# A change to a kernel

A Trainium2 kernel in raw Bass. Each change is traced through the code before it is run; then its result is given, and at the end why.

## The inputs

From the reference program:

~~~python
kernel_name = 'mk_decoder_postln_d1_seqx_r8_7aa371'
~~~

The reference program's inputs, by name, type and shape:

~~~text
x: float32 [2, 256, 256]
ctx_512: float32 [2, 512, 64]
L0_attn_Wq_down: float32 [64, 256]
L0_attn_bq_down: float32 [64]
L0_attn_Wkv_down: float32 [64, 256]
L0_attn_bkv_down: float32 [64]
L0_attn_Wq_up: float32 [128, 64]
L0_attn_bq_up: float32 [128]
L0_attn_Wk_up: float32 [128, 64]
L0_attn_bk_up: float32 [128]
L0_attn_Wv_up: float32 [256, 64]
L0_attn_bv_up: float32 [256]
L0_attn_Wo: float32 [256, 256]
L0_attn_bo: float32 [256]
L0_xattn_Wq: float32 [2048, 256]
L0_xattn_w_kc_q: float32 [16, 128, 192]
L0_xattn_w_kc_kv: float32 [16, 128, 64]
L0_xattn_W_qr: float32 [16, 192, 64]
L0_xattn_W_kr: float32 [16, 64, 64]
L0_xattn_Wo: float32 [256, 2048]
L0_ffn_gate: float32 [8, 256]
L0_ffn_expert_bias: float32 [8]
L0_ffn_w1: float32 [8, 128, 256]
L0_ffn_w2: float32 [8, 256, 128]
L0_ffn_w3: float32 [8, 128, 256]
L0_ffn_shared_w1: float32 [128, 256]
L0_ffn_shared_w2: float32 [256, 128]
L0_ffn_shared_w3: float32 [128, 256]
~~~

## The kernel

This version passes the check below. Parts that the changes do not touch are left out, as marked.

~~~python
from contextlib import ExitStack
import concourse.bass as bass
from concourse import mybir
F32 = mybir.dt.float32
F32R = mybir.dt.float32r
BF16 = mybir.dt.bfloat16
ACT = mybir.ActivationFunctionType
ALU = mybir.AluOpType
AX = mybir.AxisListType
P = 128
D = 256
T = 512
NT = T // P
SEQ = 256
NH = 16
HD = 16
NQUAD = NH // 4
NPAIR = NH // 2
LK = 512
DC = 64
NKC = LK // P
NE = 8
EPS = 1e-5
KROWS = 3 * HD
NUNIT = 2 * NPAIR
NGRP = 2 * NQUAD
ALAG = 2
PK = 776
# ... lines 29 to 34 stand in the diff
    with stack:
        def sb(name, shape, dt=F32, scope=stack):
            return scope.enter_context(nc.sbuf_tensor(name, shape, dt))
        def sem(name):
            return stack.enter_context(nc.semaphore(name))
        cx = ExitStack()
        lat = sb("lat", [P, T], scope=cx)
        rtmp = sb("rtmp", [P, 2, 2, T], scope=cx)
        pk = sb("pk", [P, PK], scope=cx)
        spread_f = sb("spread_f", [P, 4 * P], scope=cx)
# ... lines 45 to 51 stand in the diff
        own_rows = sb("own_rows", [4, 2])
        x_nat = sb("x_nat", [P, NT, D])
        x1 = sb("x1", [P, NT, D])
        x1T = sb("x1T", [P, 2, T])
        xT = x1T
        M_sb = sb("M_sb", [P, 2, NPAIR, P])
        U_sb = sb("U_sb", [P, NPAIR, D])
        kv_dup = sb("kv_dup", [P, 2 * NKC, 2, DC])
        KA = sb("KA", [P, 2 * LK], F32R)
        KB = sb("KB", [DC + 4, 2 * LK], F32R)
        resid = sb("resid", [P, NT, D])
        stats = sb("stats", [P, NT, 6])
        mv = sb("mv", [P, 3, NT, 2])
        rstd = sb("rstd", [P, 3, NT, 2])
        sh = sb("sh", [P, SH])
        sw13T = sh[:, 0:512].rearrange("p (w c h) -> p w c h", w=2, c=2)
        sw2T = sh[:, 512:768]
        gateT = sh[:, 768:784].rearrange("p (c e) -> p c e", c=2)
        ebias = sh[:, 784:792]
# ... lines 71 to 100 left out
        KS = sb("KS", [P, NPAIR, T], F32R, scope=early)
        wE = sb("wE", [P, NPAIR, P + 192], scope=early)
        wcT = sb("wcT", [96, NH, 2, P], scope=early)
        wq = sb("wq", [P, NH, D], scope=early)
        kv_scope = ExitStack()
        kvp = sb("kvp", [P, 2 * NKC + NKC + NKC, DC], scope=kv_scope)
        kv_tmp = sb("kv_tmp", [P, 2 * NKC, DC], scope=kv_scope)
        kv_scope.close()
        wu = sb("wu", [P, NH, D + DC], scope=early)
        early.close()
        kv_raw, kvc_sb, kvs_sb = kvp[:, 0:8], kvp[:, 8:12], kvp[:, 12:16]
        late = ExitStack()
        ctxn = sb("ctxn", [P, NPAIR, T], scope=late)
        x2 = sb("x2", [P, NT, D], scope=late)
# ... lines 115 to 121 stand in the diff
        before = sb("before", [P, NE, NE], scope=late)
        gexp = sb("gexp", [P, NT, NE], scope=late)
        gsc = sb("gsc", [P, 4, NT, NE], scope=late)
        cmp = sb("cmp", [P, NT, NE, 2, NE], scope=late)
        w13T = sb("w13T", [P, NE, 2, 2, P], BF16, scope=late)
        w2T = sb("w2T", [P, NE, D], BF16, scope=late)
        sb("behind_moe", [P, 4416 - 3072], scope=late)
        QA = sb("QA", [P, NQ, 2, SEQ], F32R, scope=late)
        QB = sb("QB", [DC + 4, NQ, 2, SEQ], F32R, scope=late)
        xmneg = sb("xmneg", [P, 4, 2, 2], scope=late)
        xmhi = sb("xmhi", [P, 4, 2, 2], F32R, scope=late)
        xmsplit = sb("xmsplit", [P, 4, 2, 2, 2], scope=late)
        psums = sb("psums", [P, 2, 512], scope=late)
        xrcp = sb("xrcp", [P, 2, SEQ], scope=late)
        late.close()
        ps = stack.enter_context(nc.psum_tensor("ps", [P, 8, 512], F32))
# ... lines 138 to 150 left out
        consts = sem("consts")
# ... lines 152 to 198 left out
        r_sb = [sem(f"r_sb{k}") for k in range(3)]
        st_sb = [sem(f"st_sb{k}") for k in range(3)]
# ... lines 201 to 217 left out
        xexp_sb = sem("xexp_sb")
# ... lines 219 to 223 left out
        ctxn_sb = sem("ctxn_sb")
        const2 = sem("const2")
# ... lines 226 to 234 stand in the diff
        down_done = sem("down_done")
        stored = sem("stored")
        block = stack.enter_context(nc.Block())
        @block.sync
        def _(sp):
# ... lines 240 to 249 left out
            sp.dma_start(bv_row[:], bv_up.rearrange("(a n) -> a n", a=1).broadcast_to([P, D])).then_inc(ld_bv, 16)
# ... lines 251 to 254 left out
            sp.dma_start(bo_row[:], bo.rearrange("(a n) -> a n", a=1).broadcast_to([P, D])).then_inc(ld_bo, 16)
# ... lines 256 to 265 left out
            sp.wait_ge(stored, 16 * NT)
        @block.gpsimd
        def _(pool):
            g = nc.gpsimd
            pool.dma_start(kvp[:], kv_in).then_inc(ld_kv, 16)
            g.memset(ident[:], 0.0).then_inc(consts, 1)
            pool.wait_ge(consts, 1)
            g.affine_select(out=ident[:], in_=ident[:], pattern=[[-1, P]], compare_op=ALU.not_equal, fill=1.0,
                            base=0, channel_multiplier=1).then_inc(consts, 1)
            g.memset(ones64[:], 1.0).then_inc(consts, 1)
            g.memset(eps_col[:], EPS).then_inc(consts, 1)
            g.memset(mhalf[:], -0.5).then_inc(consts, 1)
            g.memset(own_rows[:], 1.0).then_inc(mask_set, 1)
            pool.wait_ge(mask_set, 1)
            g.affine_select(out=own_rows[:], in_=own_rows[:], pattern=[[-2, 2]], compare_op=ALU.is_ge, fill=0.0,
                            base=0, channel_multiplier=1).then_inc(mask_set, 1)
# ... lines 282 to 288 stand in the diff
            g.memset(V1[:], 0.0).then_inc(v_init, 1)
            pool.wait_ge(v_init, 1)
            g.memset(V1[:, :, :, HD:HD + 1], 1.0).then_inc(v_init, 1)
            pool.wait_ge(ld_rope, 16)
            for kq in range(2):
                pool.wait_ge(half_sb, kq + 1)
                g.tensor_tensor(rtmp[:, kq, 1, :].rearrange("p (b t) -> p b t", b=2), dense[:, kq, 0, :].rearrange("p (b t) -> p b t", b=2),
                                rope[:, 0:1, :].broadcast_to([P, 2, SEQ]), ALU.mult).then_inc(rot_cos, 1)
            pool.wait_ge(ld_kv, 16)
            for b in range(2):
                bs = slice(NKC * b, NKC * b + NKC)
                H = DC // 2
                g.tensor_tensor(kv_tmp[:, bs, 0:H], kv_raw[:, bs, H:DC], kvs_sb[:, :, 0:H], ALU.mult).then_inc(kv_rot, 1)
                g.tensor_tensor(kv_tmp[:, bs, H:DC], kv_raw[:, bs, 0:H], kvs_sb[:, :, H:DC], ALU.mult).then_inc(kv_rot, 1)
                g.tensor_tensor(kv_dup[:, bs, 0, :], kv_raw[:, bs, :], kvc_sb[:], ALU.mult).then_inc(kv_rot, 1)
                pool.wait_ge(kv_rot, 5 * b + 3)
                g.tensor_tensor(kv_dup[:, bs, 0, :], kv_dup[:, bs, 0, :], kv_tmp[:, bs, :], ALU.add).then_inc(kv_rot, 1)
# ... lines 306 to 312 stand in the diff
            pool.wait_ge(ld_bo, 16)
            pool.wait_ge(ld_xn, 16)
            for t in range(NT):
                g.tensor_tensor(x_nat[:, t, :], x_nat[:, t, :], bo_row[:], ALU.add).then_inc(xbo, 1)
            def reciprocal_root(k, t):
                pool.wait_ge(mv_sb[k], t + 1)
# ... lines 319 to 325 stand in the diff
            pool.wait_ge(U_out, NPAIR // 2)
            def blank_maxima(n):
                pool.wait_ge(q_ps, n + 1)
                g.memset(QB[DC:DC + 4, n % NQ, :, :].bitcast(F32), 0.0).then_inc(qzero, 1)
# ... lines 330 to 335 stand in the diff
            g.memset(before[:], 1.0).then_inc(const2, 1)
            pool.wait_ge(const2, 1)
            g.affine_select(out=before[:], in_=before[:], pattern=[[1, NE], [-1, NE]], compare_op=ALU.is_gt, fill=0.0,
                            base=0, channel_multiplier=0).then_inc(const2, 1)
            for n in range(NUNIT + LAG - 1):
                m = n - LAG
                if m >= 0:
                    s = m % 2
                    pool.wait_ge(xexp_sb, NKC * m + 2)
                    if m >= 2:
                        pool.wait_ge(xsum_done, m - 1)
                    g.tensor_tensor(psums[:, s, :], probs[:, s, 0, :], probs[:, s, 1, :], ALU.add).then_inc(xadd_sb, 1)
                    for kc in range(2, NKC):
                        pool.wait_ge(xexp_sb, NKC * m + kc + 1)
                        pool.wait_ge(xadd_sb, 3 * m + kc - 1)
                        g.tensor_tensor(psums[:, s, :], psums[:, s, :], probs[:, s, kc, :], ALU.add).then_inc(xadd_sb, 1)
                if n + 2 < NUNIT:
# ... lines 353 to 357 left out
                if n in (3, 4):
                    reciprocal_root(0, n - 1)
                if n == NPAIR + LAG + 3:
                    reciprocal_root(1, 0)
                if n == NPAIR + LAG + 4:
# ... lines 363 to 374 stand in the diff
            return 5 if n == 1 else 6
        @block.tensor
        def _(pe):
            def bank(k):
                return ps[:, k, :]
            pe.wait_ge(ld_x, 16)
            pe.wait_ge(ld_pk, 16)
            for c in range(2):
                mm = pe.matmul(bank(4), WdT[:, c, :], xT[:, c, :], start=(c == 0), stop=(c == 1))
            mm.then_inc(lat_ps, 1)
            pe.wait_ge(lat_sb, 1)
            for swap in range(2):
                for kq in range(2):
                    rows = slice(DC * kq, DC * kq + DC)
                    pe.matmul(bank(2 * kq + swap), WuT[rows, swap, :], lat[rows, :], start=True, stop=True).then_inc(up_ps, 1)
# ... lines 390 to 427 left out
            def attn_maxT(i):
                if i == 0:
                    pe.wait_ge(consts, 2)
# ... lines 431 to 451 left out
            def attn_pv(i):
# ... lines 453 to 459 left out
                for kc in range(2):
                    for hh in range(4):
                        mm = pe.matmul(ps[32 * hh:32 * hh + 32, 4, 0:SEQ], V1[:, 2 * b + kc, 4 * g + hh, :],
                                       probs[:, i % 2, hh, kc * SEQ:(kc + 1) * SEQ], start=(kc == 0), stop=(kc == 1),
                                       tile_position=(0, 32 * hh))
                mm.then_inc(pv_done, 1)
# ... lines 466 to 472 stand in the diff
                pe.wait_ge(cn_sb, NQUAD * (t // 2 + 1))
                if t == 0:
# ... lines 475 to 479 left out
            def normed_T(k, src, t, bank_no):
                pe.wait_ge(norm_sb[k], t + 1)
                for c in range(2):
                    mm = pe.transpose(ps[:, bank_no, c * P:(c + 1) * P], src[:, t, c * P:(c + 1) * P], ident[:])
                mm.then_inc(nT_ps[k], 1)
            def context_T(b):
                if b == 0:
                    pe.wait_ge(kv_rot, 10)
                    pe.wait_ge(consts, 2)
# ... lines 489 to 537 left out
            for i in range(NGRP + 1):
                for j in range(4):
# ... lines 540 to 557 left out
                    if i == 6 and j == 1:
                        pe.wait_ge(E_out, NPAIR)
# ... lines 560 to 563 left out
                    if i == 7 and j == 2:
                        pe.wait_ge(G_out, NPAIR)
# ... lines 566 to 575 left out
            def query(n):
                b, p = n // NPAIR, n % NPAIR
                if n == 0:
                    pe.wait_ge(nT_sb[0], 2)
                    pe.wait_ge(U_out, NPAIR // 2)
                    pe.wait_ge(M_out, NPAIR)
# ... lines 582 to 606 left out
            def xmaxT(n):
                pe.wait_ge(xmsplit_sb, n + 1)
                pe.wait_ge(qlo_sb, 2 * min(NUNIT, n + 3))
# ... lines 610 to 615 left out
            def xexp(n, kc):
# ... lines 617 to 623 left out
                if u >= 2:
                    pe.wait_ge(xexp_sb, u - 1)
# ... lines 626 to 629 left out
            def xsum(n):
                if n == NUNIT - 1:
                    pe.wait_ge(xlast_sb, NKC - 1)
                else:
                    pe.wait_ge(xadd_sb, 3 * n + 3)
                for hh in range(2):
                    mm = pe.matmul(ps[DC * hh:DC * hh + DC, 4 + n % 2, SEQ:2 * SEQ], ones64[:],
                                   psums[:, n % 2, hh * SEQ:(hh + 1) * SEQ], start=True, stop=True)
                mm.then_inc(xsum_done, 1)
            def xpv(n, kc):
                b = n // NPAIR
                pe.wait_ge(xexp_sb, NKC * n + kc + 1)
                if kc == 0 and n < 2:
                    pe.wait_ge(sums_sb, NGRP)
                if kc == 0 and n >= 2:
                    pe.wait_ge(ctxn_sb, n - 1)
                for hh in range(2):
                    mm = pe.matmul(ps[DC * hh:DC * hh + DC, 4 + n % 2, 0:SEQ], kv_dup[:, NKC * b + kc, 0, :],
                                   probs[:, n % 2, kc, hh * SEQ:(hh + 1) * SEQ], start=(kc == 0), stop=(kc == NKC - 1))
                if kc == NKC - 1:
                    mm.then_inc(xpv_done, 1)
            def out_proj(t, p):
                o = ps[:, 7, 0:SEQ] if t < 2 else ps[:, t - 2, 0:SEQ]
                pe.wait_ge(ctxn_sb, NPAIR * (t // 2) + p + 1)
                if t == 1 and p == 0:
# ... lines 655 to 661 stand in the diff
                pe.wait_ge(ld_sh, 16)
                pe.wait_ge(nT_sb[1], 2 * b + 2)
                for u in range(2):
                    t = 2 * b + u
                    for c in range(2):
# ... lines 667 to 700 stand in the diff
                            lhsT, rhs = sw13T[:, w, c, :], x2T[:, c, b * SEQ:(b + 1) * SEQ]
                        else:
                            lhsT, rhs = w13T[:, e, w, c, :], xe[:, b, e, c, :]
# ... lines 704 to 717 stand in the diff
                                       stop=(e == NE - 1), skip_group_check=True)
# ... lines 719 to 725 stand in the diff
                    if n < 3 and r == 0:
                        attn_sum(NGRP - 3 + n)
                    if n < NUNIT:
                        xmax(n, r)
                    if LAG <= n < NUNIT + LAG:
                        xexp(n - LAG, r)
                    if n < 2 and r == 2:
                        attn_pv(NGRP - 2 + n)
                    if n in (3, 4) and r < 2:
                        if n == 3 and r == 0:
                            pe.wait_ge(mT_sb, NGRP)
                        if n == 4 and r == 0:
                            pe.wait_ge(r_sb[0], 3)
                        attn_proj(n - 1, ps[:, 7, 0:D], (2 * r, 2 * r + 1))
                    if n == 5 and r in (1, 3):
                        if r == 1:
                            pe.wait_ge(r_sb[0], NT)
                        else:
                            pe.wait_ge(nT_sb[0], 3)
                        normed_T(0, x1, 2 + r // 2, 7)
                    if n == NE + 4:
                        out_proj(0, 2 * r)
                        out_proj(0, 2 * r + 1)
                    if n == NE + 5 and r >= 1:
                        for p in range(3 * (r - 1), min(3 * r, NPAIR)):
                            out_proj(1, p)
                    if n == NE + 6 and r == 3:
                        normed_T(1, x2, 0, 7)
                    if n == NE + 7 and r == 1:
                        pe.wait_ge(nT_sb[1], 1)
                        normed_T(1, x2, 1, 7)
                    if n == NE + 7 and r == 3:
                        gate_scores(0, ps[:, 7, 0:SEQ])
# ... lines 759 to 769 stand in the diff
                        query(n + 2)
                if n >= LAG + 1:
# ... lines 772 to 807 stand in the diff
            act.wait_ge(lat_ps, 1)
            a.activation(lat[:], ps[:, 4, :], ACT.Identity, bias=bias_d).then_inc(lat_sb, 1)
            for kq in range(2):
# ... lines 811 to 814 left out
                a.activation(dhi[:, kq, 0, :], dense[:, kq, 0, :], ACT.Copy).then_inc(hi_sb, 1)
            def stack_out(n):
# ... lines 817 to 820 left out
                else:
                    a.activation(QS[:, 4 * half:4 * half + 2, :], ps[:, 0:2, :], ACT.Copy).then_inc(stack_act, 1)
            stack_out(0)
            for kq in range(2):
                act.wait_ge(rot_sb, kq + 1)
                a.activation(dhi[:, kq, 1, :], dense[:, kq, 1, :], ACT.Copy).then_inc(hi_sb, 1)
# ... lines 827 to 830 left out
            def attn_exp(i, pr):
# ... lines 832 to 835 left out
                for par in range(2):
                    a.activation(probs[:, i % 2, 2 * pr + par, :], ps[:, 2 + par, :], ACT.Exp, scale=0.25).then_inc(exp_sb, 1)
            def attn_sums_out(i):
# ... lines 839 to 841 left out
                a.activation(sums[:], ps[:, 4, SEQ:2 * SEQ], ACT.Copy).then_inc(sums_sb, 1)
            def step_E(p):
# ... lines 844 to 846 left out
                a.activation(E_sb[:, p % 2].rearrange("p a b -> p (a b)"), ps[0:96, 5, 0:2 * P], ACT.Copy).then_inc(E_out, 1)
            def step_G(p):
# ... lines 849 to 851 left out
                a.activation(G_sb[:, p % 2, :], ps[:, 6, 0:P], ACT.Copy).then_inc(G_out, 1)
            def step_M(p):
                act.wait_ge(M_ps, p + 1)
                a.activation(M_sb[:, :, p, :], ps[:, 7, 0:D].rearrange("p (c m) -> p c m", c=2), ACT.Copy).then_inc(M_out, 1)
            def step_U(v, o):
                act.wait_ge(U_ps, v + 1)
                a.activation(U_sb[:, 2 * v:2 * v + 2, :].rearrange("p a b -> p (a b)"), o, ACT.Copy).then_inc(U_out, 1)
            def context_T(b):
                ks = slice(b * LK, (b + 1) * LK)
                act.wait_ge(kvT_ps, b + 1)
                a.activation(KA[:, ks], ps[:, 4, :], ACT.Copy).then_inc(kvT_sb, 1)
# ... lines 863 to 865 left out
                a.activation(KB[0:DC, ks], KA[0:DC, ks].bitcast(F32), ACT.Copy).then_inc(kvT_sb, 1)
            def attn_ct(i):
                b, g = i // NQUAD, i % NQUAD
                act.wait_ge(pv_done, i + 1)
                a.activation(CT[:, g, b * SEQ:(b + 1) * SEQ], ps[:, 4, 0:SEQ], ACT.Copy).then_inc(ct_sb, 1)
            def normed_T(k, dst, t, bank_no):
                act.wait_ge(nT_ps[k], t + 1)
                a.activation(dst[:, :, t * P:(t + 1) * P], ps[:, bank_no, 0:D].rearrange("p (c q) -> p c q", c=2),
                             ACT.Copy).then_inc(nT_sb[k], 1)
# ... lines 875 to 901 left out
            def query_hi(n):
                act.wait_ge(q_ps, n + 1)
                for rows in range(2):
                    for hh in range(2):
                        h = slice(DC * hh, DC * hh + DC)
                        o = h if rows == 0 else slice(DC * (1 - hh), DC * (1 - hh) + DC)
                        a.activation(QA[o, n % NQ, hh, :], ps[h, query_bank(n), 0:SEQ], ACT.Copy).then_inc(qhi_sb, 1)
            def xexp(n, kc):
                u = NKC * n + kc
                act.wait_ge(xexp_ps, u + 1)
                if kc == 0 and n >= 2:
                    act.wait_ge(xpv_done, n - 1)
                    act.wait_ge(xadd_sb, 3 * n - 3)
# ... lines 915 to 926 stand in the diff
                    act.wait_ge(hid_sb, q - 2)
                a.activation(sil[:, q % 3, :], ps[:, up_bank(q), 0:SEQ], ACT.Silu).then_inc(sil_sb, 1)
            def maxima_rows(n):
                act.wait_ge(xmT_ps, n + 1)
                for hh in range(2):
                    a.activation(QB[DC:DC + 4, n % NQ, hh, :], ps[0:4, 6, 0:SEQ], ACT.Copy,
                                 scale=own_rows[0:4, hh:hh + 1]).then_inc(xm_sb, 1)
# ... lines 934 to 936 left out
            for n in range(NUNIT + LAG + 1):
                for r in range(4):
                    if LAG <= n < NUNIT + LAG:
# ... lines 940 to 948 left out
                    if r == 1 and 1 <= n <= NUNIT:
                        maxima_rows(n - 1)
                    if r == 3 and n + 2 < NUNIT:
                        query_hi(n + 2)
                    if n == NE + 6 and r == 3:
                        normed_T(1, x2T, 0, 7)
                    if n == NE + 7 and r == 1:
# ... lines 956 to 977 stand in the diff
            v.memset(KB[:].bitcast(F32), 1.0).then_inc(ones_ready, 1)
            dve.wait_ge(ld_pk, 16)
            dve.wait_ge(ld_rope, 16)
            for kq in range(2):
                dve.wait_ge(up_ps, 2 + kq + 1)
                v.scalar_tensor_tensor(out=rtmp[:, kq, 0, :].rearrange("p (b t) -> p b t", b=2),
                                       in0=ps[:, 2 * kq + 1, :].rearrange("p (b t) -> p b t", b=2),
                                       scalar=bias_u[:, 2 * kq + 1:2 * kq + 2],
                                       in1=rope[:, 1:2, :].broadcast_to([P, 2, SEQ]), op0=ALU.add, op1=ALU.mult).then_inc(rot_sin, 1)
            def low(kq, half):
                dve.wait_ge(hi_sb, 2 * half + kq + 1)
                v.tensor_tensor(dlo[:, kq, half, :], dense[:, kq, half, :], dhi[:, kq, half, :].bitcast(F32),
                                ALU.subtract).then_inc(lo_sb, 1)
            def rotated(kq):
                dve.wait_ge(rot_sin, kq + 1)
                dve.wait_ge(rot_cos, kq + 1)
                v.tensor_tensor(dense[:, kq, 1, :], rtmp[:, kq, 0, :], rtmp[:, kq, 1, :], ALU.add).then_inc(rot_sb, 1)
            def stack_out(n):
                half, kq = n // 2, n % 2
                dve.wait_ge(stack_ps, n + 1)
                if kq == 0:
                    v.tensor_scalar(KS[:, 4 * half + 2:4 * half + 4, :], ps[:, 2:4, :], one_rows, None, ALU.add).then_inc(stack_dve, 1)
# ... lines 1000 to 1012 left out
            for tt in range(2):
                for k in range(2):
                    ins = v.tensor_tensor(V1[:, 2 * tt + k, :, 0:HD],
                                          ps[:, v_bank(2 * tt), k * D:(k + 1) * D].rearrange("p (h r) -> p h r", r=HD),
                                          bv_row[:].rearrange("p (h r) -> p h r", r=HD), ALU.add)
                ins.then_inc(v_sb, 1)
            stack_out(2)
            stack_out(3)
            def context_lo(b):
                ks = slice(b * LK, (b + 1) * LK)
                dve.wait_ge(kvT_sb, 2 * b + 1)
                v.tensor_tensor(KA[DC:P, ks], ps[DC:P, 4, :], KA[DC:P, ks].bitcast(F32), ALU.subtract).then_inc(kvT_lo, 1)
            def attn_norm(i):
# ... lines 1026 to 1029 left out
                v.reciprocal(rcp[:], sums[:]).then_inc(rcp_sb, 1)
                dve.wait_ge(rcp_sb, i + 1)
                c = slice(b * SEQ, (b + 1) * SEQ)
                v.tensor_tensor(CN[:, g, c], CT[:, g, c], rcp[:], ALU.mult).then_inc(cn_sb, 1)
            def norm_stats(k, t, src, base):
# ... lines 1035 to 1049 stand in the diff
                if pr == 0 and i >= 2:
                    dve.wait_ge(mpad_sb, i - 1)
                v.tensor_reduce(mneg[:, i % 2, :, 2 * pr:2 * pr + 2].rearrange("p u h -> p h u"),
                                ps[:, 0:2, :].rearrange("p h (u k) -> p h u k", u=2), AX.X, ALU.max,
                                negate=True).then_inc(max_sb, 1)
            def max_split(i):
# ... lines 1056 to 1064 left out
                v.tensor_tensor(at[:, :, :, KROWS + 1], mneg[:, i % 2], mhi[:, i % 2].bitcast(F32), ALU.subtract).then_inc(mpad_sb, 1)
            def max_rows(i):
# ... lines 1067 to 1069 left out
                v.tensor_tensor(q, ps[:, 7, :].rearrange("p (s q) -> p s q", s=2), q.bitcast(F32), ALU.add).then_inc(mT_sb, 1)
            for i in range(NGRP + 1):
                for j in range(4):
# ... lines 1073 to 1082 left out
                    if i == NGRP - 1 and j >= 2:
                        if j == 2:
                            dve.wait_ge(xbo, NT)
# ... lines 1086 to 1088 left out
            def query_lo(n):
                for hh in range(2):
                    dve.wait_ge(qhi_sb, 4 * n + 4)
                    h = slice(DC * hh, DC * hh + DC)
                    v.tensor_tensor(QB[0:DC, n % NQ, hh, :], ps[h, query_bank(n), 0:SEQ], QA[h, n % NQ, hh, :].bitcast(F32),
                                    ALU.subtract).then_inc(qlo_sb, 1)
# ... lines 1095 to 1100 left out
            def xmax_split(n):
# ... lines 1102 to 1107 left out
                v.tensor_tensor(xmsplit[:, n % 4, :, :, 1], xmneg[:, n % 4], xmhi[:, n % 4].bitcast(F32),
                                ALU.subtract).then_inc(xmsplit_sb, 1)
            def xrecip(n):
# ... lines 1111 to 1114 left out
                v.reciprocal(xrcp[:, n % 2, :], ps[:, 4 + n % 2, SEQ:2 * SEQ]).then_inc(xrcp_sb, 1)
            def xnorm(n):
                b, p = n // NPAIR, n % NPAIR
                dve.wait_ge(xrcp_sb, n + 1)
                v.tensor_tensor(ctxn[:, p, b * SEQ:(b + 1) * SEQ], ps[:, 4 + n % 2, 0:SEQ], xrcp[:, n % 2, :],
                                ALU.mult).then_inc(ctxn_sb, 1)
            def routing(b):
                ts = slice(2 * b, 2 * b + 2)
                dve.wait_ge(gexp_sb, b + 1)
# ... lines 1124 to 1156 stand in the diff
                if n == NPAIR + LAG + 3:
                    norm_stats(1, 0, ps[:, 7, 0:SEQ], x1)
                if n == NPAIR + LAG + 6:
                    routing(0)
                if n < NUNIT:
                    xmax(n, 0)
                if n == NPAIR + LAG + 4:
                    norm_apply(1, 0, x2)
                    norm_stats(1, 1, ps[:, 7, 0:SEQ], x1)
                if n == NPAIR + LAG + 5:
                    norm_apply(1, 1, x2)
                if n in (4, 5):
                    norm_apply(0, n - 2, x1)
                if n < NUNIT:
                    xmax(n, 1)
                if n < NUNIT:
# ... lines 1173 to 1175 left out
                if n < NUNIT:
                    xmax(n, 3)
                    xmax_split(n)
                if n in (3, 4):
                    norm_stats(0, n - 1, ps[:, 7, 0:D], x_nat)
                if n >= LAG + 2:
                    xrecip(n - LAG - 2)
# ... lines 1183 to 1191 stand in the diff
                        if kc == 1:
                            dve.wait_ge(xsum_done, NUNIT - 2)
                        else:
                            dve.wait_ge(xlast_sb, kc - 1)
                        s = (NUNIT - 1) % 2
                        v.tensor_tensor(psums[:, s, :], probs[:, s, 0, :] if kc == 1 else psums[:, s, :], probs[:, s, kc, :],
# ... lines 1198 to 1234 stand in the diff
    inv = (np.float32(1.0) / np.power(np.float32(10000.0), half)).astype(np.float32)
    angle = np.outer(np.arange(SEQ, dtype=np.float32), inv).astype(np.float32)
    cos, sin = np.cos(angle).astype(np.float32), np.sin(angle).astype(np.float32)
# ... lines 1238 to 1243 left out
    rows = lambda a: a.reshape(NKC, P, DC).transpose(1, 0, 2)
# ... lines 1245 to 1250 left out
        for part in range(2):
# ... lines 1252 to 1256 left out
def laid_out(i):
# ... lines 1258 to 1263 left out
    down = np.concatenate([f('L0_attn_Wkv_down'), f('L0_attn_Wq_down')], 0)
# ... lines 1265 to 1312 left out
~~~

## The check

Each version is built for the chip and then run in the instruction-level simulator with its race detector on. The run must end, and the outputs must be finite and agree with the reference within bounds. A version can fail by a data race, a semaphore race, a deadlock, NaN or inf, wrong values, a read of memory that it has not written, or a refusal by the build. The simulator fills memory that was never written with NaN and refuses most reads of bytes that still belong to an earlier tile. The race detector takes semaphore waits and drains, with what follows from them, as order. Queue order serves between TensorE's matmuls and transposes, except in the row-tile case below; on another engine it does not order a compute instruction's write after an earlier compute instruction's read, whatever the distance. It also counts as data races, when nothing orders them, two engines on one PSUM bank and 32-partition quadrant, reads included; two matmuls from different row tiles of one tiling mode into one bank and quadrant; and two Pool instructions in which different Q7 cores both read or both write the same 16 partitions, the cores being counted from each operand's start partition. A wait on an engine's compute instruction covers its earlier compute instructions. Most reads of SBUF or PSUM bytes last written under another tensor's name are refused, padding included.

## Change 1, to the kernel above

~~~diff
--- before.py
+++ after.py
@@ -29,6 +29,9 @@
 SH = 792
 LAG = 2
 NQ = 2 * LAG + 1
+JOBS = ([(0, -1)] + [(0, e) for e in range(4)] + [(1, -1)] + [(0, e) for e in range(4, NE)]
+        + [(1, e) for e in range(NE)])
+LAST0 = 9
 def decoder_layer(nc, xT_in, pk_in, rope_in, spread_in, wE_in, wcT_in, wq_in, bv_up, xn_in, bo, wop_in, wu_in, sh_in,
                   kv_in, w13_in, w2_in, out):
     stack = ExitStack()
@@ -45,7 +48,6 @@
         cx.close()
         probs = sb("probs", [P, 2, NKC, 512])
         ident = sb("ident", [P, P])
-        identb = sb("identb", [P, P], BF16)
         ones64 = sb("ones64", [P, DC])
         eps_col = sb("eps_col", [P, 1])
         mhalf = sb("mhalf", [P, 1])
@@ -115,7 +117,11 @@
         x2T = sb("x2T", [P, 2, T], scope=late)
         y = sb("y", [P, NT, D], scope=late)
         xe = sb("xe", [P, 2, NE, 2, SEQ], BF16, scope=late)
-        xs = sb("xs", [P, NE, 2, D], BF16, scope=late)
+        pick = sb("pick", [P, NE, P], F32R, scope=late)
+        pick_f = sb("pick_f", [P, NE], scope=late)
+        gate_rows = sb("gate_rows", [P, 2, SEQ], F32R, scope=late)
+        ghl = sb("ghl", [P, NT, 2 * NE], F32R, scope=late)
+        gates = sb("gates", [P, 2, SEQ], scope=late)
         sil = sb("sil", [P, 3, SEQ], scope=late)
         hid = sb("hid", [P, 3, SEQ], BF16, scope=late)
         hsh = sb("hsh", [P, 2, SEQ], scope=late)
@@ -226,9 +232,13 @@
         gate_ps = sem("gate_ps")
         gexp_sb = sem("gexp_sb")
         route = [sem(f"route{b}") for b in range(2)]
-        xs_sb = sem("xs_sb")
-        xeT_ps = sem("xeT_ps")
-        xe_sb = sem("xe_sb")
+        pick_set = sem("pick_set")
+        rows_ps = sem("rows_ps")
+        rows_sb = sem("rows_sb")
+        gates_ps = sem("gates_ps")
+        gates_sb = sem("gates_sb")
+        xe_dve = sem("xe_dve")
+        xe_pool = sem("xe_pool")
         up_done = sem("up_done")
         sil_sb = sem("sil_sb")
         hid_sb = sem("hid_sb")
@@ -282,7 +292,6 @@
             pool.wait_ge(mask_set, 2)
             g.affine_select(out=own_rows[:], in_=own_rows[:], pattern=[[2, 2]], compare_op=ALU.is_ge, fill=0.0,
                             base=1, channel_multiplier=-1).then_inc(mask_set, 1)
-            g.tensor_copy(identb[:], ident[:]).then_inc(consts, 1)
             g.memset(mpad[:], 0.0).then_inc(mpad_zero, 1)
             pool.wait_ge(ld_spread, 16)
             g.tensor_copy(spread[:].rearrange("p a b c -> p (a b c)"), spread_f[:]).then_inc(spread_sb, 1)
@@ -306,7 +315,7 @@
                 pool.wait_ge(kv_rot, 5 * b + 4)
                 g.tensor_copy(kv_dup[:, bs, 1, :], kv_dup[:, bs, 0, :]).then_inc(kv_rot, 1)
             g.memset(sel[:], 0.0).then_inc(consts, 1)
-            pool.wait_ge(consts, 7)
+            pool.wait_ge(consts, 6)
             g.affine_select(out=sel[:].rearrange("p (g r) -> p g r", g=4), in_=sel[:].rearrange("p (g r) -> p g r", g=4),
                             pattern=[[-32, 4], [0, 32]], compare_op=ALU.not_equal, fill=1.0,
                             base=-HD, channel_multiplier=1).then_inc(consts, 1)
@@ -319,7 +328,7 @@
                 g.tensor_tensor(rstd[:, k, t, 0:1], mv[:, k, t, 1:2], eps_col[:], ALU.add).then_inc(ve_sb[k], 1)
                 pool.wait_ge(ve_sb[k], t + 1)
                 g.tensor_tensor(rstd[:, k, t, 1:2], rstd[:, k, t, 0:1], mhalf[:], ALU.pow).then_inc(rstd_sb[k], 1)
-            pool.wait_ge(consts, 8)
+            pool.wait_ge(consts, 7)
             for t in range(2):
                 reciprocal_root(0, t)
             pool.wait_ge(M_out, NPAIR)
@@ -330,6 +339,14 @@
                 pool.wait_ge(qzero, n + 1)
             blank_maxima(0)
             blank_maxima(1)
+            g.memset(pick_f[:], 0.0).then_inc(pick_set, 1)
+            for part in range(2):
+                pool.wait_ge(pick_set, part + 1)
+                g.affine_select(out=pick_f[:], in_=pick_f[:], pattern=[[-1, NE]], compare_op=ALU.not_equal, fill=1.0,
+                                base=-NE * part, channel_multiplier=1).then_inc(pick_set, 1)
+            pool.wait_ge(pick_set, 3)
+            g.tensor_copy(pick[:], pick_f[:].unsqueeze(2).broadcast_to([P, NE, P])).then_inc(pick_set, 1)
+            g.memset(gate_rows[:].bitcast(F32), 0.0).then_inc(pick_set, 1)
             pool.wait_ge(exp_sb, 4 * NGRP)
             pool.dma_start(w13T[:], w13_in).then_inc(ld_moe, 16)
             pool.dma_start(w2T[:], w2_in).then_inc(ld_moe, 16)
@@ -363,12 +380,28 @@
                     reciprocal_root(1, 1)
             reciprocal_root(1, 2)
             reciprocal_root(1, 3)
-            for t in range(NT):
+            def scaled(k):
+                pool.wait_ge(gates_sb, k // 2 + 1)
+                e = 4 * (k // 2) + 2 + k % 2
+                g.tensor_tensor(xe[:, 1, e], x2T[:, :, SEQ:2 * SEQ], gates[:, k % 2, :].unsqueeze(1).broadcast_to([P, 2, SEQ]),
+                                ALU.mult).then_inc(xe_pool, 1)
+            scaled(0)
+            scaled(1)
+            scaled(2)
+            for t in range(2):
+                reciprocal_root(2, t)
+            scaled(3)
+            for t in (2, 3):
                 reciprocal_root(2, t)
         def up_bank(q):
             return 4 + q % 3
-        def scaled_bank(q):
-            return (6, 7)[q % 2] if q < NE else (7, 1)[q % 2]
+        def gates_bank(b, v):
+            return (7, 6)[v % 2] if b == 0 else (7, 1)[v % 2]
+        def xe_ready(b, e):
+            if b == 0:
+                return xe_dve, e + 1
+            k = 2 * (e // 4) + e % 2 + 1
+            return (xe_pool, k) if e // 2 % 2 else (xe_dve, NE + k)
         def v_bank(t):
             return (4, 7)[t // 2]
         def query_bank(n):
@@ -466,7 +499,7 @@
             def attn_sum(i):
                 b, g = i // NQUAD, i % NQUAD
                 if i == 0:
-                    pe.wait_ge(consts, 8)
+                    pe.wait_ge(consts, 7)
                 pe.wait_ge(ct_sb, i + 1)
                 pe.matmul(ps[:, 4, SEQ:2 * SEQ], sel[:], CT[:, g, b * SEQ:(b + 1) * SEQ], start=True, stop=True).then_inc(sum_ps, 1)
             def attn_proj(t, o, gs):
@@ -655,7 +688,8 @@
                     pe.wait_ge(r_sb[1], 1)
                 if t >= 2 and p == 0:
                     pe.wait_ge(xmax_sb, 4 * NUNIT)
-                mm = pe.matmul(o, ctxn[:, p, t * P:(t + 1) * P], U_sb[:, p, :], start=(p == 0), stop=(p == NPAIR - 1))
+                    pe.matmul(o, ident[:], x1[:, t, :], start=True, stop=False)
+                mm = pe.matmul(o, ctxn[:, p, t * P:(t + 1) * P], U_sb[:, p, :], start=(p == 0 and t < 2), stop=(p == NPAIR - 1))
                 if p == NPAIR - 1:
                     mm.then_inc(proj_ps[1], 1)
             def gate_scores(b, o):
@@ -667,34 +701,47 @@
                         mm = pe.matmul(o[:, u * NE:(u + 1) * NE], x2T[:, c, t * P:(t + 1) * P], gateT[:, c, :],
                                        start=(c == 0), stop=(c == 1))
                 mm.then_inc(gate_ps, 1)
-            def scaled_T(b, e):
-                q = NE * b + e
-                if q == 0:
+            def gates_T(b, o):
+                pe.wait_ge(route[b], 9)
+                for u in range(2):
+                    mm = pe.transpose(o[0:2 * NE, u * P:(u + 1) * P], ghl[:, 2 * b + u, :].bitcast(F32), ident[:])
+                mm.then_inc(rows_ps, 1)
+            def spread_gates(b, v):
+                pe.wait_ge(rows_sb, b + 1)
+                if b == 0 and v == 0:
+                    pe.wait_ge(pick_set, 5)
+                if b == 0 and v == 1:
                     pe.wait_ge(xm_sb, 2 * NUNIT)
-                if q == 1:
-                    pe.wait_ge(gexp_sb, 1)
-                if q == NE + 1:
+                if b == 1 and v == 0:
+                    pe.wait_ge(xe_dve, NE)
+                if b == 1 and v == 1:
                     pe.wait_ge(nT_sb[1], NT)
-                if q >= 2:
-                    pe.wait_ge(xe_sb, q - 1)
-                pe.wait_ge(xs_sb, q + 1)
-                o = ps[:, scaled_bank(q), 0:SEQ].bitcast(BF16)
-                for c in range(2):
-                    for u in range(2):
-                        mm = pe.transpose(o[:, c * SEQ + u * P:c * SEQ + (u + 1) * P], xs[:, e, u, c * P:(c + 1) * P], identb[:])
-                mm.then_inc(xeT_ps, 1)
+                if b == 0 and v >= 2:
+                    pe.wait_ge(xe_dve, 2 * v - 2)
+                if b == 1 and v == 2:
+                    pe.wait_ge(xe_dve, NE + 2)
+                if b == 1 and v == 3:
+                    pe.wait_ge(gates_sb, 1)
+                for k in range(2):
+                    mm = pe.matmul(ps[:, gates_bank(b, v), k * SEQ:(k + 1) * SEQ], pick[:, 2 * v + k, :], gate_rows[:, b, :],
+                                   start=True, stop=True)
+                mm.then_inc(gates_ps, 1)
+            def base_rows(b, u):
+                pe.matmul(ps[:, 2 + b, u * D:(u + 1) * D], ident[:], x2[:, 2 * b + u, :], start=(u == 0), stop=False,
+                          skip_group_check=True)
             def up(q):
-                b, e = q // (NE + 1), q % (NE + 1) - 1
+                b, e = JOBS[q]
                 if q < 2:
                     pe.wait_ge(ctxn_sb, NUNIT - 1 + q)
                 if q == 1:
                     pe.wait_ge(ld_moe, 32)
                 if q == 2:
-                    pe.wait_ge(xe_sb, NE - 1)
+                    pe.wait_ge(xe_dve, NE)
                 if q >= 3:
                     pe.wait_ge(hid_sb, q - 2)
                 if e >= 0:
-                    pe.wait_ge(xe_sb, NE * b + e + 1)
+                    sem_, count = xe_ready(b, e)
+                    pe.wait_ge(sem_, count)
                 for w in range(2):
                     for c in range(2):
                         if e < 0:
@@ -704,14 +751,12 @@
                         mm = pe.matmul(ps[:, up_bank(q), w * SEQ:(w + 1) * SEQ], lhsT, rhs, start=(c == 0), stop=(c == 1))
                 mm.then_inc(up_done, 1)
             def down(q):
-                b, e = q // (NE + 1), q % (NE + 1) - 1
+                b, e = JOBS[q]
                 pe.wait_ge(hid_sb, q + 1)
-                if q == 0:
-                    pe.wait_ge(xexp_sb, NKC * NUNIT)
                 for u in range(2):
                     o = ps[:, 2 + b, u * D:(u + 1) * D]
                     if e < 0:
-                        mm = pe.matmul(o, hsh[:, b, u * P:(u + 1) * P], sw2T, start=(u == 0), stop=False,
+                        mm = pe.matmul(o, hsh[:, b, u * P:(u + 1) * P], sw2T, start=False, stop=False,
                                        skip_group_check=True)
                     else:
                         mm = pe.matmul(o, hid[:, q % 3, u * P:(u + 1) * P], w2T[:, e, :], start=False,
@@ -719,7 +764,7 @@
                 mm.then_inc(down_done, 1)
             query(0)
             query(1)
-            for n in range(NUNIT + LAG + 1):
+            for n in range(NUNIT + LAG):
                 for r in range(4):
                     if n == 0 and r % 2 == 0:
                         attn_exp(NGRP - 1, r // 2)
@@ -759,11 +804,18 @@
                     if n == NUNIT:
                         out_proj(2, r)
                         out_proj(3, r)
-                    if n == NUNIT + 1 and r >= 2:
-                        out_proj(2, 2 + r)
-                        out_proj(3, 2 + r)
-                    if n >= NUNIT + 1:
-                        scaled_T(0, 4 * (n - NUNIT - 1) + r)
+                    if n == NUNIT and r == 2:
+                        gates_T(0, ps[:, 7, 0:SEQ])
+                    if n == NUNIT and r == 3:
+                        spread_gates(0, 0)
+                    if n == NUNIT + 1 and r == 1:
+                        out_proj(2, 4)
+                        out_proj(3, 4)
+                        spread_gates(0, 1)
+                    if n == NUNIT + 1 and r == 3:
+                        out_proj(2, 5)
+                        out_proj(3, 5)
+                        spread_gates(0, 2)
                     if r == 1 and 1 <= n <= NUNIT:
                         xmaxT(n - 1)
                     if r == 3 and n + 2 < NUNIT:
@@ -772,36 +824,48 @@
                     for kc in range(NKC):
                         xpv(n - LAG - 1, kc)
                     xsum(n - LAG - 1)
+            spread_gates(0, 3)
+            for kc in range(NKC):
+                xpv(NUNIT - 1, kc)
+            xsum(NUNIT - 1)
             out_proj(2, 6)
             out_proj(3, 6)
             up(0)
+            pe.wait_ge(xexp_sb, NKC * NUNIT)
+            base_rows(0, 0)
             out_proj(2, 7)
             out_proj(3, 7)
             up(1)
             up(2)
+            base_rows(0, 1)
+            up(3)
             down(0)
-            up(3)
             normed_T(1, x2, 2, 0)
             normed_T(1, x2, 3, 1)
             down(1)
             up(4)
+            gate_scores(1, bank(0))
+            up(5)
             down(2)
-            gate_scores(1, bank(0))
-            for q in range(5, NE + 2):
+            up(6)
+            down(3)
+            down(4)
+            up(7)
+            gates_T(1, bank(0))
+            base_rows(1, 0)
+            spread_gates(1, 0)
+            base_rows(1, 1)
+            spread_gates(1, 1)
+            down(5)
+            for q in range(8, len(JOBS)):
                 up(q)
                 down(q - 2)
-            down(NE)
-            for e in range(2):
-                scaled_T(1, e)
-            down(NE + 1)
-            for e in range(NE):
-                up(NE + 2 + e)
-                if e + 2 < NE:
-                    scaled_T(1, e + 2)
-                if e >= 2:
-                    down(NE + e)
-            down(2 * NE)
-            down(2 * NE + 1)
+                if q == 10:
+                    spread_gates(1, 2)
+                if q == 11:
+                    spread_gates(1, 3)
+            down(len(JOBS) - 2)
+            down(len(JOBS) - 1)
         @block.scalar
         def _(act):
             a = nc.scalar
@@ -915,12 +979,18 @@
                 a.activation(probs[:, n % 2, kc, :], ps[:, 2 + u % 2, :], ACT.Exp).then_inc(xexp_sb, 1)
             def gate_exp(b, o):
                 act.wait_ge(gate_ps, b + 1)
-                a.activation(gexp[:, 2 * b:2 * b + 2].rearrange("p a b -> p (a b)"), o[:, 0:2 * NE], ACT.Exp,
-                             scale=-1.0).then_inc(gexp_sb, 1)
-            def scaled_T(q):
-                act.wait_ge(xeT_ps, q + 1)
-                a.activation(xe[:, q // NE, q % NE].rearrange("p c q -> p (c q)"),
-                             ps[:, scaled_bank(q), 0:SEQ].bitcast(BF16), ACT.Copy).then_inc(xe_sb, 1)
+                a.activation(gexp[:, 2 * b:2 * b + 2].rearrange("p a b -> p (a b)"), o[:, 0:2 * NE], ACT.Tanh,
+                             scale=0.5).then_inc(gexp_sb, 1)
+            def gates_T(b, o):
+                act.wait_ge(rows_ps, b + 1)
+                if b == 0:
+                    act.wait_ge(pick_set, 5)
+                a.activation(gate_rows[0:2 * NE, b, :], o[0:2 * NE, 0:SEQ], ACT.Copy).then_inc(rows_sb, 1)
+            def gates_out(v):
+                act.wait_ge(gates_ps, 4 + v + 1)
+                if v == 3:
+                    act.wait_ge(xe_pool, 2)
+                a.activation(gates[:].rearrange("p k q -> p (k q)"), ps[:, gates_bank(1, v), :], ACT.Copy).then_inc(gates_sb, 1)
             def silu(q):
                 act.wait_ge(up_done, q + 1)
                 if q >= 3:
@@ -956,22 +1026,23 @@
                         normed_T(1, x2T, 1, 7)
                     if n == NE + 7 and r == 3:
                         gate_exp(0, ps[:, 7, 0:SEQ])
-                    if n >= NUNIT + 1:
-                        scaled_T(4 * (n - NUNIT - 1) + r)
+                    if n == NUNIT and r == 2:
+                        gates_T(0, ps[:, 7, 0:SEQ])
             for q in range(4):
                 silu(q)
             normed_T(1, x2T, 2, 0)
             normed_T(1, x2T, 3, 1)
             silu(4)
             gate_exp(1, ps[:, 0, :])
-            for q in range(5, NE + 2):
+            silu(5)
+            silu(6)
+            gates_T(1, ps[:, 0, :])
+            silu(7)
+            gates_out(1)
+            for q in range(8, len(JOBS)):
                 silu(q)
-            scaled_T(NE)
-            scaled_T(NE + 1)
-            for e in range(NE):
-                silu(NE + 2 + e)
-                if e + 2 < NE:
-                    scaled_T(NE + e + 2)
+                if q == 12:
+                    gates_out(3)
         @block.vector
         def _(dve):
             v = nc.vector
@@ -1035,15 +1106,17 @@
                 if k < 2:
                     dve.wait_ge(proj_ps[k], t + 1)
                 else:
-                    dve.wait_ge(down_done, (NE + 1) * (t // 2 + 1))
-                v.tensor_tensor(resid[:, t, :], src, base[:, t, :], ALU.add).then_inc(r_sb[k], 1)
-                dve.wait_ge(r_sb[k], t + 1)
-                v.bn_stats(stats[:, t, :], resid[:, t, :]).then_inc(st_sb[k], 1)
+                    dve.wait_ge(down_done, LAST0 + 1 if t < 2 else len(JOBS))
+                if base is not None:
+                    v.tensor_tensor(resid[:, t, :], src, base[:, t, :], ALU.add).then_inc(r_sb[k], 1)
+                    dve.wait_ge(r_sb[k], t + 1)
+                    src = resid[:, t, :]
+                v.bn_stats(stats[:, t, :], src).then_inc(st_sb[k], 1)
                 dve.wait_ge(st_sb[k], t + 1)
                 v.bn_aggr(mv[:, k, t, :], stats[:, t, :]).then_inc(mv_sb[k], 1)
-            def norm_apply(k, t, dst):
+            def norm_apply(k, t, dst, src=None):
                 dve.wait_ge(rstd_sb[k], t + 1)
-                v.tensor_scalar(dst[:, t, :], resid[:, t, :], mv[:, k, t, 0:1], rstd[:, k, t, 1:2], ALU.subtract,
+                v.tensor_scalar(dst[:, t, :], resid[:, t, :] if src is None else src, mv[:, k, t, 0:1], rstd[:, k, t, 1:2], ALU.subtract,
                                 ALU.mult).then_inc(norm_sb[k], 1)
             def attn_max(i, pr):
                 dve.wait_ge(max_ps, 2 * i + pr + 1)
@@ -1124,33 +1197,32 @@
                 if b == 0:
                     dve.wait_ge(ld_sh, 16)
                     dve.wait_ge(const2, 2)
-                v.tensor_scalar(gsc[:, 0, ts], gexp[:, ts], 1.0, None, ALU.add).then_inc(route[b], 1)
+                v.tensor_scalar(gsc[:, 1, ts], gexp[:, ts], 0.5, 0.5, ALU.mult, ALU.add).then_inc(route[b], 1)
                 dve.wait_ge(route[b], 1)
-                v.reciprocal(gsc[:, 1, ts], gsc[:, 0, ts]).then_inc(route[b], 1)
+                v.tensor_tensor(gsc[:, 2, ts], gsc[:, 1, ts], ebias.unsqueeze(1).broadcast_to([P, 2, NE]), ALU.add).then_inc(route[b], 1)
                 dve.wait_ge(route[b], 2)
-                v.tensor_tensor(gsc[:, 2, ts], gsc[:, 1, ts], ebias.unsqueeze(1).broadcast_to([P, 2, NE]), ALU.add).then_inc(route[b], 1)
-                dve.wait_ge(route[b], 3)
                 mine = gsc[:, 2, ts, :].unsqueeze(3).broadcast_to([P, 2, NE, NE])
                 other = gsc[:, 2, ts, :].unsqueeze(2).broadcast_to([P, 2, NE, NE])
                 v.tensor_tensor(cmp[:, ts, :, 1, :], other, mine, ALU.is_equal).then_inc(route[b], 1)
                 v.tensor_tensor(cmp[:, ts, :, 0, :], other, mine, ALU.is_gt).then_inc(route[b], 1)
-                dve.wait_ge(route[b], 4)
+                dve.wait_ge(route[b], 3)
                 v.tensor_tensor(cmp[:, ts, :, 1, :], cmp[:, ts, :, 1, :], before[:].unsqueeze(1).broadcast_to([P, 2, NE, NE]),
                                 ALU.mult).then_inc(route[b], 1)
+                dve.wait_ge(route[b], 5)
+                v.tensor_reduce(gsc[:, 0, ts], cmp[:, ts].rearrange("p t e s j -> p t e (s j)"), AX.X, ALU.add).then_inc(route[b], 1)
                 dve.wait_ge(route[b], 6)
-                v.tensor_reduce(gsc[:, 0, ts], cmp[:, ts].rearrange("p t e s j -> p t e (s j)"), AX.X, ALU.add).then_inc(route[b], 1)
-                dve.wait_ge(route[b], 7)
                 v.scalar_tensor_tensor(out=gsc[:, 3, ts], in0=gsc[:, 0, ts], scalar=1.5, in1=gsc[:, 1, ts], op0=ALU.is_lt,
                                        op1=ALU.mult).then_inc(route[b], 1)
+                dve.wait_ge(route[b], 7)
+                v.tensor_copy(ghl[:, ts, 0:NE], gsc[:, 3, ts]).then_inc(route[b], 1)
+                dve.wait_ge(route[b], 8)
+                v.tensor_tensor(ghl[:, ts, NE:2 * NE], gsc[:, 3, ts], ghl[:, ts, 0:NE].bitcast(F32), ALU.subtract).then_inc(route[b], 1)
             def scaled(b, e):
-                if e == 0:
-                    dve.wait_ge(route[b], 8)
-                q = NE * b + e
-                if b == 1:
-                    dve.wait_ge(xeT_ps, e + 1)
-                for u in range(2):
-                    ins = v.tensor_scalar(xs[:, e, u, :], x2[:, 2 * b + u, :], gsc[:, 3, 2 * b + u, e:e + 1], None, ALU.mult)
-                ins.then_inc(xs_sb, 1)
+                k = e % 2
+                dve.wait_ge(gates_ps, 4 * b + e // 2 + 1)
+                v.tensor_tensor(xe[:, b, e], x2T[:, :, b * SEQ:(b + 1) * SEQ],
+                                ps[:, gates_bank(b, e // 2), k * SEQ:(k + 1) * SEQ].unsqueeze(1).broadcast_to([P, 2, SEQ]),
+                                ALU.mult).then_inc(xe_dve, 1)
             query_lo(0)
             query_lo(1)
             for n in range(NUNIT + LAG + 2):
@@ -1183,9 +1255,12 @@
                     xnorm(n - LAG - 2)
                 if n + 2 < NUNIT:
                     query_lo(n + 2)
-                if n == NUNIT:
-                    for e in range(NE):
-                        scaled(0, e)
+                if NUNIT <= n < NUNIT + 3:
+                    scaled(0, 2 * (n - NUNIT))
+                    scaled(0, 2 * (n - NUNIT) + 1)
+                if n == NUNIT + 2:
+                    scaled(0, NE - 2)
+                    scaled(0, NE - 1)
                 if n == NUNIT + 1:
                     for kc in range(1, NKC):
                         dve.wait_ge(xexp_sb, NKC * (NUNIT - 1) + kc + 1)
@@ -1198,37 +1273,42 @@
                                         ALU.add).then_inc(xlast_sb, 1)
             def hidden(q):
                 dve.wait_ge(sil_sb, q + 1)
-                b, e = q // (NE + 1), q % (NE + 1) - 1
+                b, e = JOBS[q]
                 dst = hsh[:, b, :] if e < 0 else hid[:, q % 3, :]
                 if q >= 3:
                     dve.wait_ge(down_done, q - 2)
                 v.tensor_tensor(dst, sil[:, q % 3, :], ps[:, up_bank(q), SEQ:2 * SEQ], ALU.mult).then_inc(hid_sb, 1)
             hidden(0)
             for t in (2, 3):
-                norm_stats(1, t, ps[:, t - 2, 0:D], x1)
+                norm_stats(1, t, ps[:, t - 2, 0:D], None)
+            hidden(1)
             for t in (2, 3):
-                norm_apply(1, t, x2)
-            for q in range(1, 5):
+                norm_apply(1, t, x2, ps[:, t - 2, 0:D])
+            hidden(2)
+            hidden(3)
+            hidden(4)
+            routing(1)
+            hidden(5)
+            hidden(6)
+            scaled(1, 0)
+            hidden(7)
+            scaled(1, 1)
+            for q in range(8, len(JOBS)):
                 hidden(q)
-            routing(1)
-            for q in range(5, NE + 1):
-                hidden(q)
-            for e in range(4):
-                scaled(1, e)
-            hidden(NE + 1)
-            for t in range(2):
-                norm_stats(2, t, ps[:, 2, t * D:(t + 1) * D], x2)
-            for e in range(NE):
-                hidden(NE + 2 + e)
-                if e + 4 < NE:
-                    scaled(1, e + 4)
-                if e == 1:
-                    norm_apply(2, 0, y)
-                    norm_apply(2, 1, y)
+                if q == 10:
+                    scaled(1, 4)
+                if q == 11:
+                    for t in range(2):
+                        norm_stats(2, t, ps[:, 2, t * D:(t + 1) * D], None)
+                if q == 12:
+                    scaled(1, 5)
+                if q == 13:
+                    for t in range(2):
+                        norm_apply(2, t, y, ps[:, 2, t * D:(t + 1) * D])
             for t in (2, 3):
-                norm_stats(2, t, ps[:, 3, (t - 2) * D:(t - 1) * D], x2)
+                norm_stats(2, t, ps[:, 3, (t - 2) * D:(t - 1) * D], None)
             for t in (2, 3):
-                norm_apply(2, t, y)
+                norm_apply(2, t, y, ps[:, 3, (t - 2) * D:(t - 1) * D])
 def rotary_tables():
     import numpy as np
     half = np.arange(0, DC, 2, dtype=np.float32) / np.float32(DC)
~~~

### Trace

1. Diff, in order.
   - `JOBS` and `LAST0 = 9` are added, and `identb` goes.
   - `xs` is replaced by `pick`, `pick_f`, `gate_rows`, `ghl`, `gates`.
   - Semaphores `xs_sb`, `xeT_ps`, `xe_sb` go; `pick_set`, `rows_ps`, `rows_sb`, `gates_ps`, `gates_sb`, `xe_dve`, `xe_pool` come.
   - Pool: `consts` waits become 6 and 7, `pick` and `gate_rows` are built, and `scaled(k)` is new.
   - PE: residuals enter PSUM through `ident`, `gates_T` and `spread_gates` use banks 7, 6, 0, 1, `up`/`down` follow `JOBS`, and the main loop is one trip shorter.
   - ACT: Tanh replaces Exp, with new `gates_T` and `gates_out`.
   - DVE: `norm_stats`/`norm_apply` read PSUM, `routing` is renumbered, `scaled` is rewritten, and the tail is reordered.

2. `consts`. Increments are now ident memset 1, affine 2, ones64 3, eps 4, mhalf 5, sel memset 6, sel affine 7. The waits 6, 7 (Pool) and 7 (`attn_sum`) match; printed waits of 2 still mean ident is ready.

3. `routing`. Sigmoid gives 1, bias add 2, is_equal 3, is_gt 4, the `before` product 5, reduce 6, selection 7, hi copy 8, lo subtract 9. The product waits for 3, reduce for 5, selection for 6, hi copy for 7, lo for 8, and PE for 9. Every producer is covered. `0.5*tanh(x/2)+0.5` equals the former `1/(1+exp(-x))`.

4. Gate rows. `pick_f` puts 1 at partition e and at e+8. `pick_set` runs 1, 2, 3, then 4 (`pick`) and 5 (`gate_rows` memset). The transpose of `ghl` puts the high part on row e and the low part on row 8+e, so `pick[:, e, :]` sums both onto every partition. Rows 16 to 127 of `gate_rows` are zero from the memset. ACT waits `pick_set` 5 before its first write, and PE before its first read. No unwritten byte is read.

5. Job indices. `JOBS[0]=(0,-1)`, 1..4 are (0,0..3), 5 is (1,-1), 6..9 are (0,4..7), 10..17 are (1,0..7). Job 9 ends half 0, so `LAST0 + 1` = 10 is right, and the last wait is 18. `xe_ready`: (1,0),(1,1),(1,4),(1,5) give `xe_dve` 9, 10, 11, 12, which is the DVE order. (1,2),(1,3),(1,6),(1,7) give `xe_pool` 1, 2, 3, 4, which is Pool's order.

6. Are banks reused too early?
   - Half 0 uses 7, 6, 7, 6. v=0 follows `rows_sb`; v=1 waits `xm_sb` 32; v=2 and 3 wait `xe_dve` 2 and 4.
   - `up(2)` takes bank 6 after `xe_dve` 8.
   - Half 1 uses 7, 1, 7, 1. v=0 waits `xe_dve` 8; v=1 waits `nT_sb[1]` 4; v=2 waits `xe_dve` 10; v=3 waits `gates_sb` 1, ACT's read of bank 1.
   - `gates_T(1)` in bank 0 waits `route[1]` 9, which follows `gate_exp`'s read.
   
   All reads are finished before each overwrite, so the collision that the Trainium skill's page "PSUM — Partial Sum Buffer" describes per bank and quadrant has no opening here.

7. Seeds in PSUM. `base_rows(b,0)` has `start=True`, which clears the bits of the whole bank; `base_rows(b,1)` with start False overwrites clear columns D:2D. The same PSUM page states both behaviours. `down(0)` comes after both half 0 seeds, and `down(5)` after both for bank 3. `pe.wait_ge(xexp_sb, NKC * NUNIT)` moved ahead of the first seed, so the attention scores in banks 2 and 3 have been read. `out_proj(2/3, 0)` starts with `ident` times x1, and p=0 then does not restart. x2 rows 0..3 were awaited by `normed_T`'s `norm_sb[1]` waits.

8. Does direct PSUM normalisation lose a wait? For t=2,3 `r_sb[1]` no longer increments; its printed wait is for 1, met by t=0. `normed_T(1,x2,2,0)` overwrites bank 0 after `norm_sb[1]` 3, which is the DVE apply reading bank 0; bank 1 needs 4. Reuse of `stats[:, t]` for k=2 follows the `rstd_sb[1]` wait, itself after Pool's `mv_sb[1]` wait, which covers the old `bn_aggr`. For k=2 DVE reads bank 2 after `down_done` 10 while PE's `down` matmuls write only bank 3. The removed waits are replaced.

9. Deadlock, first trips. At n=16 DVE runs `routing(0)`, `xnorm(12)`, then waits `gates_ps` 1. PE at r=2 needs `route[0]` 9 and `ctxn_sb` no higher than 12, which `xnorm(11)` gave at n=15. At n=17 r=1, `out_proj(2,4)` needs `ctxn_sb` 13, already given; r=3 needs 14, from DVE before its `scaled(0,2)`. `spread_gates(0,3)` needs `xe_dve` 4, reached before DVE's `xlast_sb` work. `xsum(15)` then gets 3. No cycle.

10. Deadlock, middle. PE `up(5)` needs hid 3, `up(6)` 4, `down(4)` and `up(7)` 5; DVE has done hidden(0..4) before `routing(1)`, whose `gexp_sb` 2 comes after `up(4)`. `down(5)` needs hidden(5), right after routing. DVE's hidden(6), scaled(1,0), hidden(7) need `gates_ps` 5 and `down_done` 5, both earlier or independent on PE. At q=10, after `down(8)`, `spread_gates(1,2)` has `xe_dve` 10, and DVE's `scaled(1,4)` gets 7.

11. Deadlock, last. `spread_gates(1,3)` follows `down(9)`; `up(12)` and `up(13)` take `xe_pool` 1 and 2 from `gates_sb` 1. ACT after silu(12) waits `xe_pool` 2 and `gates_ps` 8, then gives `gates_sb` 2. Pool's third product then runs, followed by roots (2,0),(2,1), which DVE wants after hidden(13). `up(16)` and `up(17)` get `xe_pool` 3 and 4. Everything drains.

12. Who makes x2T visible to DVE and Pool? `gates_ps` follows `rows_sb`, an ACT instruction behind ACT's x2T copies for that half; Pool gets it through `gates_sb`. `gates` is rewritten only after `xe_pool` 2. Each DVE product has one PSUM operand, and Pool's are in SBUF.

13. Space and aliasing. The new late tensors take 4096+32+2048+256+2048 = 8480 bytes against 8192, so later names slide by 288, less 256 from `identb`. `pick` sits 45056 bytes into the late scope and is written before `pool.wait_ge(exp_sb, 4 * NGRP)`. Could it cover early data still read by the last attention unit? The preceding `blank_maxima(1)` waits `q_ps` 2, so PE has finished everything before query(1), leaving only unit 7's exponent matmuls, the last PV products and sums. The early tensors ahead of KS are in left-out lines, so no overlap can be shown.

14. Forecast. Counts, banks and order all close. The riskiest new access is the early `pick`/`gate_rows` write over the early scope; the printed line ordering it is `pool.wait_ge(q_ps, n + 1)` with the M_out and U_out waits, sufficient unless the unseen layout puts unit 7's operands there. A pass is expected, with a data race as the residual risk.

Verdict before the run: it passes the check (chance of passing: 77 in 100).

### Result

The version passed the check. It also gave the right result on a Trainium2 chip.

## Why change 1 passed

A near version failed with a data race:

~~~text
PsumBankConflict: PSUM bank conflict (core 0): Activation READ(ps) and the earlier DVE READ(ps) both use PSUM bank 7, partitions 0-31, and nothing orders them: the earlier instruction is DVE instruction #326 and engine Activation is only synchronized with DVE instructions through #323.
Prior Instruction I-3409 : DVE TensorTensor wait:S[gates_ps]>=5 out=[dt.bfloat16@xe_set+4096:[[8192, 128], [1, 512]]] in=[dt.float32@x2T_set+256:[[1024, 128], [512, 2], [1, 256]], dt.float32@ps_set+3584:[[4096, 128], [0, 2], [1, 256]]] op=AluOpType.mult  update:S[xe_dve]++1
[cut]
~~~

From that version to this one (the hunks that bear on the fault; one other is left out):

~~~diff
--- before.py
+++ after.py
@@ -382,6 +382,7 @@
             reciprocal_root(1, 3)
             def scaled(k):
-                pool.wait_ge(gates_sb, k + 1)
-                g.tensor_tensor(xe[:, 1, 2 * k + 1], x2T[:, :, SEQ:2 * SEQ], gates[:, k % 2, :].unsqueeze(1).broadcast_to([P, 2, SEQ]),
+                pool.wait_ge(gates_sb, k // 2 + 1)
+                e = 4 * (k // 2) + 2 + k % 2
+                g.tensor_tensor(xe[:, 1, e], x2T[:, :, SEQ:2 * SEQ], gates[:, k % 2, :].unsqueeze(1).broadcast_to([P, 2, SEQ]),
                                 ALU.mult).then_inc(xe_pool, 1)
             scaled(0)
@@ -400,5 +401,6 @@
             if b == 0:
                 return xe_dve, e + 1
-            return (xe_pool, e // 2 + 1) if e % 2 else (xe_dve, NE + e // 2 + 1)
+            k = 2 * (e // 4) + e % 2 + 1
+            return (xe_pool, k) if e // 2 % 2 else (xe_dve, NE + k)
         def v_bank(t):
             return (4, 7)[t // 2]
@@ -715,11 +717,10 @@
                 if b == 1 and v == 1:
                     pe.wait_ge(nT_sb[1], NT)
-                if v >= 2:
-                    sem_, count = xe_ready(b, 2 * v - 4)
-                    pe.wait_ge(sem_, count)
-                    if b == 0:
-                        pe.wait_ge(xe_dve, 2 * v - 2)
-                    else:
-                        pe.wait_ge(gates_sb, v - 1)
+                if b == 0 and v >= 2:
+                    pe.wait_ge(xe_dve, 2 * v - 2)
+                if b == 1 and v == 2:
+                    pe.wait_ge(xe_dve, NE + 2)
+                if b == 1 and v == 3:
+                    pe.wait_ge(gates_sb, 1)
                 for k in range(2):
                     mm = pe.matmul(ps[:, gates_bank(b, v), k * SEQ:(k + 1) * SEQ], pick[:, 2 * v + k, :], gate_rows[:, b, :],
@@ -986,7 +989,7 @@
             def gates_out(v):
                 act.wait_ge(gates_ps, 4 + v + 1)
-                if v >= 2:
-                    act.wait_ge(xe_pool, v - 1)
-                a.activation(gates[:, v % 2, :], ps[:, gates_bank(1, v), SEQ:2 * SEQ], ACT.Copy).then_inc(gates_sb, 1)
+                if v == 3:
+                    act.wait_ge(xe_pool, 2)
+                a.activation(gates[:].rearrange("p k q -> p (k q)"), ps[:, gates_bank(1, v), :], ACT.Copy).then_inc(gates_sb, 1)
             def silu(q):
                 act.wait_ge(up_done, q + 1)
@@ -1035,11 +1038,10 @@
             silu(6)
             gates_T(1, ps[:, 0, :])
-            gates_out(0)
             silu(7)
             gates_out(1)
             for q in range(8, len(JOBS)):
                 silu(q)
-                if q in (11, 13):
-                    gates_out((q - 7) // 2)
+                if q == 12:
+                    gates_out(3)
         @block.vector
         def _(dve):
@@ -1291,5 +1293,5 @@
             scaled(1, 0)
             hidden(7)
-            scaled(1, 2)
+            scaled(1, 1)
             for q in range(8, len(JOBS)):
                 hidden(q)
@@ -1300,5 +1302,5 @@
                         norm_stats(2, t, ps[:, 2, t * D:(t + 1) * D], None)
                 if q == 12:
-                    scaled(1, 6)
+                    scaled(1, 5)
                 if q == 13:
                     for t in range(2):
~~~

The easiest place to break was the half 1 gate spread, where DVE and Activation both consume PSUM. A wait before the next PE write does not separate two readers of one bank.

Here each bank has one reading engine per spread. `gates_bank(1, v)` gives 7, 1, 7, 1. DVE's `scaled(1, 0)`, `scaled(1, 1)`, `scaled(1, 4)` and `scaled(1, 5)` read bank 7. Activation runs only `gates_out(1)` and `gates_out(3)`, both on bank 1. The line `a.activation(gates[:].rearrange("p k q -> p (k q)"), ps[:, gates_bank(1, v), :], ACT.Copy)` moves a whole bank, so Pool gets both experts of that spread.

The near version split each bank by columns. The message's DVE read at `ps_set+3584` is bank 7, columns 0 to 255, with output `xe_set+4096`: `scaled(1, 0)`. It waited for `gates_ps` 5. The Activation read is likely `gates_out(0)`, on `SEQ:2 * SEQ` of bank 7 behind the same count, with nothing between the two.

The deciding rule, that two engines' reads of one bank and quadrant need order, is in the message and the PSUM skill page, which measured ScalarE and VectorE reads colliding on disjoint columns. The near version on a chip: not run.

The trace in hindsight. The forecast was right, but the risk named last was not the one the near version exposes. Step 6 decided the bank question and is false in its inference: "All reads are finished before each overwrite, so the collision [...] has no opening here". The near version's conflict is between two reads, whatever the overwrites. The true closure is DVE alone on bank 7 and Activation alone on bank 1 in the half 1 spreads.

Step 13 is false in "leaving only unit 7's exponent matmuls, the last PV products and sums": `attn_proj(n - 1, ...)` for tiles 2 and 3 also runs later, at n 3 and 4. Its layout argument rested on left-out lines. The pass settles that doubt and the deadlock question for this version.

To carry over. When a change lets both Activation and DVE consume one PSUM result, check that their reads, even of disjoint columns, are in different banks or quadrants or are ordered by a wait. Waits that protect only the next matmul's overwrite do not show this.
